# A change to a kernel

A Trainium2 kernel in raw Bass. Each change is traced through the code before it is run; then its result is given, and at the end why.

## The inputs

From the reference program:

~~~python
kernel_name = 'mk_conv_preact_d2_conv_nchw64_r2_cadf5b'
~~~

The reference program's inputs, by name, type and shape:

~~~text
x: float32 [8, 32, 128, 128]
L0_conv_depthwise_weights: float32 [32, 1, 3, 3]
L0_conv_pointwise_weights: float32 [32, 32, 1, 1]
L0_conv_attention_weights: float32 [32, 32]
L0_conv_global_attention_weight: float32 [32, 32]
L1_conv_w_off: float32 [64, 32, 3, 3]
L1_conv_w_conv: float32 [32, 32, 3, 3]
L1_conv_b_conv: float32 [32]
~~~

## The kernel

This version passes the check below. Parts that the changes do not touch are left out, as marked.

~~~python
import concourse.bass as bass
from concourse import mybir
# ... lines 3 to 8 stand in the diff
    NB, C, H, W = x.shape
    Q = C
    P = 4 * Q
    S = H // 2
    BL = H // 4
    WP = W + 2
    HQ, WQ = H // 2, W // 2
    WQP = WQ + 2
    KR = 8
    NK = HQ // KR
    NG = BL // 4
    CH = KR * WQ
# ... lines 21 to 30 stand in the diff
            return ctx.enter_context(nc.sbuf_tensor(name, shape, dt))
        def pb(name, shape):
            return ctx.enter_context(nc.psum_tensor(name, shape, fp32))
        def sem(name):
            return ctx.enter_context(nc.semaphore(name))
        x_pairs = sb("x_pairs", [P, S + 1, WP])
        x1_pairs = sb("x1_pairs", [P, S, WP])
        map_pairs = sb("map_pairs", [P, S, WP])
        x1_rows = [sb(f"x1_rows{n}", [P, BL, W]) for n in range(2)]
        x1_quads = sb("x1_quads", [P, HQ + 2, WQP])
        row_wts = [sb(f"row_wts{n}", [P, 2, KR, WQ]) for n in range(2)]
        col_wts = [sb(f"col_wts{n}", [P, KR, 2, WQ]) for n in range(2)]
        dv = [sb(f"dv{n}", [P, KR + 1, WQ]) for n in range(2)]
# ... lines 44 to 48 left out
        mapped = sb("mapped", [P, 4 * KR, WQ])
        w1_base = sb("w1_base", [P, 3, 2 * C])
        w1 = sb("w1", [P, 3, 2 * C])
        wo_base = sb("wo_base", [P, 3, P])
        wo = [sb(f"wo{n}", [P, 3, P]) for n in range(2)]
        w2_base = sb("w2_base", [P, 3, 2 * C])
        w2 = sb("w2", [P, 3, 2 * C])
        mean_x = sb("mean_x", [P, 1])
        mean_1 = [sb(f"mean_1{n}", [P, 1]) for n in range(2)]
        rstd_1 = [sb(f"rstd_1{n}", [P, 1]) for n in range(2)]
        rstd_x = sb("rstd_x", [P, 1])
        stats = sb("stats", [P, 10, 6])
        stats_c = side2[0:Q, 0:4, 0, 0:60].rearrange("p q (n s) -> p q n s", s=6)
        mv = sb("mv", [Q, 2])
# ... lines 63 to 69 stand in the diff
        conv_b_col = sb("conv_b_col", [P, 1])
        far = [sb(f"far{n}", [P, NK]) for n in range(2)]
        far_image = sb("far_image", [P, NB])
        flat = map_pairs[:, :, :].rearrange("p s w -> p (s w)")
        ident = flat[0:64, 0:64]
        centre_tap = sb("centre_tap", [P, 2 * C])
        ones = sb("ones", [P, 1])
        is_far = sb("is_far", [1, 1], mybir.dt.int32)
        source = x1_rows[1]
        coord = row_wts[0]
        grid = row_wts[1]
        index = dh[0][:, :, :].rearrange("p h w -> p (h w)")[:, 0:W]
# ... lines 82 to 101 left out
        c1_ps = [pb(f"c1_ps{n}", [P, 4 * W]) for n in range(2)]
        c2_ps = [pb(f"c2_ps{n}", [P, 4 * W]) for n in range(2)]
        s_load = sem("weights_loaded")
        s_setup = {e: sem(f"setup_{e}") for e in ("pool", "dve", "act", "pe")}
        x_loaded = sem("x_loaded")
        halo_x1 = [sem(f"x1_pairs_loaded{n}") for n in range(2)]
# ... lines 108 to 115 stand in the diff
        b1_summed = sem("b1_summed")
        bo_summed = sem("bo_summed")
# ... lines 118 to 121 left out
        conv1_done = sem("conv1_done")
# ... lines 123 to 127 left out
        centre_ready = sem("centre_ready")
# ... lines 129 to 131 left out
        out_ready = sem("out_ready")
# ... lines 133 to 139 left out
        source_used = sem("source_used")
        coord_ready = sem("coord_ready")
        hat_step = sem("hat_step")
# ... lines 143 to 151 stand in the diff
        def _(sp):
            sp.dma_start(w_off_sb, off_w.rearrange("o c a b -> o (c a b)")).then_inc(s_load, DMA)
            sp.dma_start(w_conv_sb, conv_w.rearrange("o c a b -> o (c a b)")).then_inc(s_load, DMA)
            sp.dma_start(pw_sb, pw_w.rearrange("o c a b -> o (c a b)")).then_inc(s_load, DMA)
            sp.dma_start(soft_in[:, 0, :], att_w).then_inc(s_load, DMA)
            sp.dma_start(soft_in[:, 1, :], glob_w).then_inc(s_load, DMA)
            for j in range(4):
                sp.dma_start(dw_sb[Q * j:Q * j + Q, :], dw_w.rearrange("c o a b -> c (o a b)")).then_inc(s_load, DMA)
                sp.dma_start(conv_b_col[Q * j:Q * j + Q, :],
                             conv_b.rearrange("(c o) -> c o", o=1)).then_inc(s_load, DMA)
            def load_x(i):
                for j in range(4):
                    lo, hi = (1 if j == 0 else 0), (S - 1 if j == 3 else S)
                    first = 2 * lo - 1 + j
                    rows = x[i, :, first:first + 2 * (hi - lo) - 1:2, :]
# ... lines 167 to 221 stand in the diff
            def turn(i, par, prev, nxt):
                if nxt:
                    wait_apart(conv1_done, 8 * (i + 1))
                    load_x(i + 1)
                wait_apart(x1_ready, 8 * (i + 1))
                if prev:
# ... lines 228 to 251 stand in the diff
            load_x(0)
            turn(0, 0, False, True)
            with sp.Fori(0, (NB - 2) // 2) as n:
                turn(2 * n + 1, 1, True, True)
# ... lines 256 to 268 stand in the diff
                    v = b + NB
                    wait_apart(conv1_done, 8 * v)
# ... lines 271 to 273 left out
                    for half in range(2):
                        move_x1_pairs(0, half)
# ... lines 276 to 282 stand in the diff
                                                 x1_rows[0][Q * r:Q * r + Q, 8 * band:8 * band + 8, :])\
# ... lines 284 to 295 stand in the diff
            pe.wait_ge(s_setup["dve"], 2)
            for t in range(TAPS):
# ... lines 298 to 302 left out
            nc.tensor.matmul(c1_ps[0][0:32, 0:32], soft_e[:, 1, :], ident[0:32, 0:32], start=True, stop=True)\
              .then_inc(s_setup["pe"], 1)
            pe.wait_ge(s_setup["dve"], 3)
            nc.tensor.matmul(c1_ps[1][0:32, 0:32], pw_sb, glob_t, start=True, stop=True).then_inc(s_setup["pe"], 1)
            pe.wait_ge(s_setup["dve"], 4)
            nc.tensor.matmul(c2_ps[0][:, 0:32], att_rep, pg, start=True, stop=True).then_inc(s_setup["pe"], 1)
            def conv_2rows(bank, weights, pairs, g):
                last = None
                for kx in range(3):
                    for t in range(2):
                        s = 8 * g + t
                        last = nc.tensor.matmul(bank[64 * t:64 * t + 64, :], weights[:, kx, :],
                                                pairs[:, s:s + 7:2, kx:kx + W], start=(kx == 0), stop=(kx == 2))
                return last
            def mean_sum(bank, col, weights, mean):
                last = None
                for t in range(2):
                    for kx in range(3):
                        last = nc.tensor.matmul(bank[64 * t:64 * t + 64, col:col + 1], weights[:, kx, :], mean[:, :],
                                                start=(kx == 0), stop=(kx == 2))
                return last
            def conv1(i, m):
                if m == 0:
                    pe.wait_ge(w1_ready, i + 1)
                    mean_sum(c1_ps[1], 0, w1, mean_x).then_inc(b1_summed, 1)
                if m == 1:
# ... lines 329 to 335 stand in the diff
                for kx in range(3):
                    last = nc.tensor.matmul(c1_ps[0][:, 0:1], wo[par][:, kx, :], mean_1[par][:, :],
                                            start=(kx == 0), stop=(kx == 2))
                last.then_inc(bo_summed, 1)
# ... lines 340 to 348 stand in the diff
                    conv_2rows(c2_ps[m % 2], w2, map_pairs, OUT_GROUPS[m]).then_inc(conv2_done, 1)
            def offsets(par, k):
                for n in range(2):
                    for kx in range(3):
                        s = KR * k + 4 * n
                        last = nc.tensor.matmul(off_ps[k % 2][:, CH * n:CH * n + CH], wo[par][:, kx, :],
                                                x1_pairs[:, s:s + 4, kx:kx + W], start=(kx == 0), stop=(kx == 2))
                last.then_inc(off_done, 1)
            def turn(i, par, prev, nxt):
                for k in range(NK):
# ... lines 359 to 365 stand in the diff
                        pe.wait_ge(off_used, NK * i + k - 1)
                    offsets(par, k)
                    if k == 0 and prev:
                        conv2(i - 1, 1)
                    if k == 2 and prev:
                        conv2(i - 1, 2)
                    if k == 3 and prev:
                        conv2(i - 1, 3)
                    if k == 6:
                        pe.wait_ge(w2_ready, i + 1)
                        mean_sum(c2_ps[0], 0, w2, mean_1[par]).then_inc(b2_summed, 1)
                        conv2(i, 0)
                    if 3 <= k <= 6 and nxt:
                        conv1(i + 1, 2 * (k - 3))
                        conv1(i + 1, 2 * (k - 3) + 1)
                if nxt:
                    offsets_bias(i + 1, 1 - par)
# ... lines 383 to 386 left out
            with pe.Fori(0, (NB - 2) // 2) as n:
                turn(2 * n + 1, 1, True, True)
                turn(2 * n + 2, 0, True, True)
            turn(NB - 1, 1, True, False)
            for n in (1, 2, 3):
                conv2(NB - 1, n)
            pe.wait_ge(far_ready, 1)
            nc.tensor.matmul(c1_ps[0][0:1, 0:NB], ones[:, :], far_image[:, :], start=True, stop=True)\
              .then_inc(far_summed, 1)
            pe.wait_ge(is_far_ready, 1)
            with pe.If(pe.value_load(is_far[0:1, 0:1], min_val=0, max_val=1) != 0):
                with pe.Fori(0, NB) as b:
                    v = b + NB
                    for m in range(NG):
                        conv1(v, m)
# ... lines 402 to 408 stand in the diff
                    pe.wait_ge(w2_ready, v + 1)
                    pe.wait_ge(out_ready, 8 * v)
                    mean_sum(c2_ps[0], 0, w2, mean_1[0]).then_inc(b2_summed, 1)
# ... lines 412 to 414 left out
        def _(act):
            act.wait_ge(s_setup["dve"], 1)
            for a in range(2):
# ... lines 418 to 431 stand in the diff
                                     ACT.Identity, bias=bias_1[:, :]).then_inc(x1_ready, 1)
            def offset_biases(i):
                act.wait_ge(bo_summed, i + 1)
                src = c1_ps[0][:, 0:1]
                act.activation(bias_o[:, 0:1], src, ACT.Copy, scale=-1.0)
                act.activation(bias_o[:, 1:2], src, ACT.Copy).then_inc(bo_ready, 1)
                act.wait_ge(bo_ready, i + 1)
            def weights(i, par, k, prev):
                act.wait_ge(off_done, NK * i + k + 1)
                if prev or k >= 2:
                    act.wait_ge(side_done, NK * i + k - 1)
                    act.wait_ge(centre_ready, NK * i + k - 1)
                dr = off_ps[k % 2][:, 0:2 * CH:2].rearrange("p (h w) -> p h w", h=KR)
                dc = off_ps[k % 2][:, 1:2 * CH:2].rearrange("p (h w) -> p h w", h=KR)
# ... lines 446 to 448 left out
                act.activation(col_wts[n][:, :, 0, :], dc, ACT.Relu, bias=bias_o[:, 1:2], scale=-1.0)
                act.activation(col_wts[n][:, :, 1, :], dc, ACT.Relu, bias=bias_o[:, 0:1]).then_inc(wts_ready, 1)
                act.wait_ge(wts_ready, NK * i + k + 1)
                act.activation(off_ps[n][:, :], off_ps[n][:, :], ACT.Abs, bias=bias_o[:, 0:1]).then_inc(abs_ready, 1)
                act.wait_ge(abs_ready, NK * i + k + 1)
# ... lines 454 to 460 stand in the diff
                    d0 = 1 - q // 2
                    act.activation(x1_quads[Q * q:Q * q + Q, dst, d0:d0 + WQ + 1],
                                   x1_quads[Q * q:Q * q + Q, src, d0:d0 + WQ + 1], ACT.Copy).then_inc(clamped, 1)
                act.wait_ge(clamped, 8 * i + 4 * part + 2)
                act.activation(x1_quads[0:64, lo:hi, 0:1], x1_quads[0:64, lo:hi, 1:2], ACT.Copy).then_inc(clamped, 1)
                act.activation(x1_quads[64:128, lo:hi, WQ + 1:WQ + 2], x1_quads[64:128, lo:hi, WQ:WQ + 1],
                               ACT.Copy).then_inc(clamped, 1)
            def turn(i, par, prev, nxt):
                for k in range(NK):
                    weights(i, par, k, prev)
                    if k in (0, 2):
                        clamp(i, k // 2)
                    if 3 <= k <= 6 and nxt:
                        x1_group(i + 1, 1 - par, 2 * (k - 3), prev)
                        x1_group(i + 1, 1 - par, 2 * (k - 3) + 1, prev)
                if nxt:
                    offset_biases(i + 1)
            for m in range(NG):
                x1_group(0, 0, m, False)
            offset_biases(0)
            turn(0, 0, False, True)
            with act.Fori(0, (NB - 2) // 2) as n:
                turn(2 * n + 1, 1, True, True)
                turn(2 * n + 2, 0, True, True)
            turn(NB - 1, 1, True, False)
            act.wait_ge(is_far_ready, 1)
            with act.If(act.value_load(is_far[0:1, 0:1], min_val=0, max_val=1) != 0):
# ... lines 488 to 494 stand in the diff
                    for k in range(NK):
                        act.wait_ge(off_done, NK * v + k + 1)
                        act.wait_ge(mapped_ready, NK * v + k)
                        for a in range(2):
                            d = off_ps[k % 2][:, a:2 * CH:2].rearrange("p (h w) -> p h w", h=KR)
                            last = act.activation(coord[:, a, :, :], d, ACT.Identity, bias=bias_o[:, 0:1])
                        last.then_inc(off_used, 1)
        @block.gpsimd
# ... lines 503 to 509 stand in the diff
            pool.affine_select(out=ident, in_=ident, compare_op=ALU.not_equal, fill=1.0, base=0,
                               pattern=[[-1, 64]], channel_multiplier=1).then_inc(s_setup["pool"], 1)
# ... lines 512 to 521 stand in the diff
                    ins.then_inc(pool_step, 1)
                def settle(apart=False):
                    pool.wait_ge(pool_step, pool_base + POOL_STEPS * i + steps[0])
                    if apart:
                        pool.sem_inc(pool_step, 1)
                        steps[0] += 1
                for k in range(NK):
                    if k in (0, NK // 2 - 1):
                        pool.wait_ge(clamped, 8 * i + (4 if k == 0 else 8))
                    n = k % 2
                    r0 = KR * k
                    if prev or k >= 2:
                        pool.wait_ge(side_done, NK * i + k - 1)
                        pool.wait_ge(mapped_ready, NK * i + k - 1)
                    step(pool.tensor_tensor(dv[n][:, :, :], x1_quads[:, r0 + 1:r0 + KR + 2, 1:WQ + 1],
                                            x1_quads[:, r0:r0 + KR + 1, 1:WQ + 1], ALU.subtract))
                    step(pool.tensor_tensor(dh[n][:, :, :], x1_quads[:, r0:r0 + KR + 2, 1:WQ + 2],
                                            x1_quads[:, r0:r0 + KR + 2, 0:WQ + 1], ALU.subtract))
                    settle()
                    pool.tensor_tensor(dhv[n][:, :, :], dh[n][:, 1:KR + 2, :], dh[n][:, 0:KR + 1, :],
                                       ALU.subtract).then_inc(maps_ready, 1)
                    pool.wait_ge(wts_ready, NK * i + k + 1)
                    step(pool.tensor_tensor(centre[n][:, :, :], row_wts[n][:, 1, :, :], dv[n][:, 0:KR, :], ALU.mult))
                    settle()
                    below = dv[n][:, 1:KR + 1, :]
                    step(pool.tensor_tensor(below, row_wts[n][:, 0, :, :], below, ALU.mult))
                    settle()
                    step(pool.tensor_tensor(centre[n][:, :, :], below, centre[n][:, :, :], ALU.subtract))
# ... lines 550 to 566 stand in the diff
                          allow_small_or_imprecise_dtypes=True).then_inc(grid_ready, 1)
                for wh in range(2):
                    for hh in range(2):
                        q = slice(Q * (2 * wh + hh), Q * (2 * wh + hh) + Q)
                        pool.wait_ge(grid_ready, 1 + 2 * (2 * wh + hh))
                        pool.iota(grid[q, 0, :, :], pattern=[[1, KR], [0, WQ]], base=HQ * hh, channel_multiplier=0,
# ... lines 573 to 581 stand in the diff
            base = [0]
            def step(ins):
                steps[0] += 1
                return ins.then_inc(dve_step, 1)
            def settle(apart=False):
                dve.wait_ge(dve_step, base[0] + steps[0])
                if apart:
                    dve.sem_inc(dve_step, 1)
                    steps[0] += 1
            dve.wait_ge(s_load, 13 * DMA)
# ... lines 592 to 597 left out
            dve.tensor_scalar(soft_m, soft_r, -1.0, None, ALU.mult).then_inc(s_setup["dve"], 1)
# ... lines 599 to 609 left out
            dve.memset(x_pairs[0:Q, 0:1, :], 0.0).then_inc(s_setup["dve"], 1)
            dve.wait_ge(s_setup["pe"], 1)
            dve.tensor_copy(glob_t, c1_ps[0][0:32, 0:32]).then_inc(s_setup["dve"], 1)
            dve.wait_ge(s_setup["pe"], 2)
            dve.tensor_copy(pg, c1_ps[1][0:32, 0:32]).then_inc(s_setup["dve"], 1)
            dve.wait_ge(s_setup["pe"], 3)
            step(dve.tensor_copy(mix_t, c2_ps[0][:, 0:32]))
            settle()
            for rp in range(2):
                for ky in range(3):
                    j = rp + ky
                    p = slice(Q * j, Q * j + Q)
                    for kx in range(3):
                        step(dve.tensor_scalar(w1_base[p, kx, C * rp:C * rp + C], mix_t[p, :],
                                               dw_sb[p, 3 * ky + kx:3 * ky + kx + 1], None, ALU.mult))
                    step(dve.tensor_copy(
                        wo_base[p, :, 2 * C * rp:2 * C * rp + 2 * C].rearrange("p x (o c) -> p x o c", o=2),
                        off_ps[0][p, 192 * ky:192 * ky + 192].rearrange("p (x c o) -> p x o c", x=3, o=2)))
                    step(dve.tensor_copy(w2_base[p, :, C * rp:C * rp + C],
# ... lines 629 to 644 stand in the diff
            def pads(pairs, mean):
                step(dve.tensor_copy(pairs[:, 0:S, 0:WP:WP - 1], mean[:, :].unsqueeze(2).broadcast_to([P, S, 2])))
                step(dve.tensor_copy(pairs[0:Q, 0, 1:W + 1], mean[0:Q, :].broadcast_to([Q, W])))
                step(dve.tensor_copy(pairs[3 * Q:P, S - 1, 1:W + 1], mean[3 * Q:P, :].broadcast_to([Q, W])))
            def x_stats(i):
                dve.wait_ge(x_loaded, 5 * DMA * (i + 1))
                step(dve.bn_stats(stats[:, 0, :], x_pairs[:, 0, 1:W + 1]))
                step(dve.bn_stats(stats[:, 1, :], x_pairs[:, 2:7:2, 1:W + 1]))
                for g in range(1, NG):
                    step(dve.bn_stats(stats[:, g + 1, :], x_pairs[:, 8 * g:8 * g + 7:2, 1:W + 1]))
# ... lines 655 to 672 stand in the diff
                    dve.wait_ge(off_done, NK * i)
                pads(x1_pairs, mean_1[par])
                settle()
                dve.tensor_scalar(wo[par][:, :, :], wo_base[:, :, :], rstd_1[par][:, :], None, ALU.mult)\
                   .then_inc(wo_ready, 1)
            def prepare_conv2(i, par):
                pads(map_pairs, mean_1[par])
                settle()
                dve.tensor_scalar(w2[:, :, :], w2_base[:, :, :], rstd_1[par][:, :], None, ALU.mult)\
# ... lines 682 to 686 left out
            def add_conv2(i, par, n):
                for m in range(*OUT_STEPS[n]):
                    g = OUT_GROUPS[m]
                    rows = x1_rows[par][:, 4 * g:4 * g + 4, :]
                    dve.wait_ge(conv2_done, 8 * i + m + 1)
                    dve.scalar_tensor_tensor(rows, c2_ps[m % 2][:, :].rearrange("p (b w) -> p b w", b=4), bias_2[:, :],
                                             rows, ALU.add, ALU.add).then_inc(out_ready, 1)
            def deform(i, k):
# ... lines 695 to 705 left out
                step(dve.tensor_tensor(side[:, :, :, :], both_sides(dhv[n][:, 1:KR + 1, 0:WQ]),
                                       twice(row_wts[n][:, 0, :, :]), ALU.mult))
                step(dve.tensor_tensor(side2[:, :, :, :], both_sides(dhv[n][:, 0:KR, 0:WQ]),
                                       twice(row_wts[n][:, 1, :, :]), ALU.mult))
                settle()
                step(dve.tensor_tensor(side[:, :, :, :], side[:, :, :, :], side2[:, :, :, :], ALU.subtract))
                settle()
                step(dve.tensor_tensor(side[:, :, :, :], side[:, :, :, :], both_sides(dh[n][:, 1:KR + 1, 0:WQ]),
                                       ALU.add))
                settle()
                dve.tensor_tensor(side[:, :, :, :], side[:, :, :, :], col_wts[n][:, :, :, :], ALU.mult)\
                   .then_inc(side_done, 1)
                dve.wait_ge(side_done, NK * i + k + 1)
# ... lines 719 to 727 stand in the diff
            def turn(i, par, prev, nxt):
                for k in range(NK):
                    if k == 0 and nxt:
                        x_stats(i + 1)
                    if k == 1 and prev:
                        add_conv2(i - 1, 1 - par, 1)
                    if k == 2 and prev:
                        dve.wait_ge(off_used, NK * i)
                        step(dve.reduce_max(far_image[:, bass.ds(i - 1, 1)], far[1 - par][:, :], AX))
                    if k == 3 and prev:
                        add_conv2(i - 1, 1 - par, 2)
                    if k == 4:
                        if prev:
                            add_conv2(i - 1, 1 - par, 3)
                        prepare_conv2(i, par)
                    if k >= 4 and nxt:
                        x1_stats(i + 1, 1 - par, 2 * (k - 4))
                        x1_stats(i + 1, 1 - par, 2 * (k - 4) + 1)
                    if k == 6:
                        conv2_bias(i)
                    if k == 7:
                        add_conv2(i, par, 0)
                        if nxt:
                            x1_norm(i + 1, 1 - par)
                    deform(i, k)
            def fill(upto):
                assert steps[0] <= upto, (steps[0], upto)
                if steps[0] < upto:
                    dve.sem_inc(dve_step, upto - steps[0])
# ... lines 757 to 773 left out
            dve.wait_ge(off_used, NK * NB)
            dve.reduce_max(far_image[:, NB - 1:NB], far[1][:, :], AX).then_inc(far_ready, 1)
            dve.wait_ge(far_summed, 1)
            dve.reduce_max(far_image[0:1, 0:1], c1_ps[0][0:1, 0:NB], AX).then_inc(far_ready, 1)
            dve.wait_ge(far_ready, 2)
            dve.tensor_scalar(is_far[:, :], far_image[0:1, 0:1], 0.0, None, ALU.is_gt).then_inc(is_far_ready, 1)
            def hat(c, source_index, at):
                dve.tensor_scalar(neg_hat[:, :, :], c, source_index, None, ALU.subtract).then_inc(hat_step, 1)
                dve.wait_ge(hat_step, at + 1)
                dve.scalar_tensor_tensor(dist[:, :, :], neg_hat[:, :, :], -1.0, neg_hat[:, :, :],
                                         ALU.mult, ALU.max).then_inc(hat_step, 1)
                dve.wait_ge(hat_step, at + 2)
                dve.tensor_scalar(neg_hat[:, :, :], dist[:, :, :], -1.0, 0.0, ALU.add, ALU.min).then_inc(hat_step, 1)
                dve.wait_ge(hat_step, at + 3)
            def general_chunk(b, k):
                v = b + NB
                total = mapped[:, KR * (k % 4):KR * (k % 4) + KR, :]
# ... lines 791 to 797 stand in the diff
                step(dve.tensor_scalar(coord[:, 1, :, :], coord[:, 1, :, :], 0.0, float(W - 1), ALU.max, ALU.min))
                settle()
                step(dve.tensor_scalar(coord[:, 0, :, :], coord[:, 0, :, :], float(H - 1), None, ALU.min))
                step(dve.memset(total, 0.0))
                settle()
                for band in range(NS):
# ... lines 804 to 810 stand in the diff
                            at = at_row + 1 + col * 4
                            dve.wait_ge(hat_step, at)
                            hat(coord[:, 1, :, :], index[:, bass.ds(col, 1)], at)
                            dve.scalar_tensor_tensor(row_sum, neg_hat[:, :, :], source[:, row, bass.ds(col, 1)],
                                                     row_sum, ALU.mult, ALU.add).then_inc(hat_step, 1)
                        at_end = at_row + 1 + 4 * W
                        dve.wait_ge(hat_step, at_end)
                        hat(coord[:, 0, :, :], index[:, bass.ds(row + 32 * band, 1)], at_end)
# ... lines 819 to 830 stand in the diff
                    base[0] = general_base + GENERAL_STEPS * b
                    steps[0] = 0
                    x_stats(v)
                    for m in range(NG):
                        x1_stats(v, 0, m)
                    x1_norm(v, 0)
                    dve.wait_ge(out_ready, 8 * v)
# ... lines 838 to 864 left out
~~~

## The check

Each version is built for the chip and then run in the instruction-level simulator with its race detector on. The run must end, and the outputs must be finite and agree with the reference within bounds. A version can fail by a data race, a semaphore race, a deadlock, NaN or inf, wrong values, a read of memory that it has not written, or a refusal by the build. The simulator fills memory that was never written with NaN and refuses most reads of bytes that still belong to an earlier tile.

## Change 1, to the kernel above

~~~diff
--- before.py
+++ after.py
@@ -3,6 +3,7 @@
 from contextlib import ExitStack
 def deformable_preact_kernel(nc, x, dw_w, pw_w, att_w, glob_w, off_w, conv_w, conv_b, out):
     fp32 = mybir.dt.float32
+    int32 = mybir.dt.int32
     ALU = mybir.AluOpType
     ACT = mybir.ActivationFunctionType
     AX = mybir.AxisListType.X
@@ -21,10 +22,11 @@
     TAPS = 9
     EPS = 1e-5
     DMA = 16
+    MAP_DMAS = 12
+    STORES = 4
     OUT_GROUPS = [0, 1, 5, 2, 6, 3, 7, 4]
     OUT_STEPS = [(0, 1), (1, 3), (3, 5), (5, 8)]
-    STORE_BLOCKS = [[(0, 8), (20, 24)], [(8, 20), (24, 32)]]
-    GROUPS = [0, 1, 5, 2, 3, 4, 6, 7]
+    STORE_BLOCKS = [(0, 8), (8, 32)]
     ctx = ExitStack()
     with ctx:
         def sb(name, shape, dt=fp32):
@@ -63,7 +65,7 @@
         var_eps = sb("var_eps", [Q, 1])
         rs = sb("rs", [Q, 1])
         minus_one = sb("minus_one", [P, 1])
-        minus_half = sb("minus_half", [Q, 1])
+        newton = sb("newton", [Q, 1])
         bias_1 = sb("bias_1", [P, 1])
         bias_o = sb("bias_o", [P, 2])
         bias_2 = sb("bias_2", [P, 1])
@@ -108,8 +110,6 @@
         quad_x1 = [sem(f"x1_quads_loaded{n}") for n in range(2)]
         map_moved = [sem(f"map_moved{n}") for n in range(4)]
         stored = [sem(f"stored{n}") for n in range(2)]
-        var_ready = sem("var_ready")
-        rs_ready = sem("rs_ready")
         w1_ready = sem("w1_ready")
         wo_ready = sem("wo_ready")
         w2_ready = sem("w2_ready")
@@ -143,9 +143,9 @@
         sp_step = sem("sp_step")
         dve_step = sem("dve_step")
         pool_step = sem("pool_step")
-        DVE_STEPS = 136
+        DVE_STEPS = 168
         POOL_STEPS = 72
-        GENERAL_STEPS = 136
+        GENERAL_STEPS = 200
         NS = H // 32
         block = ctx.enter_context(nc.Block())
         @block.sync
@@ -167,55 +167,57 @@
                     sp.dma_start(x_pairs[Q * j:Q * j + Q, lo:hi, 1:W + 1], rows).then_inc(x_loaded, DMA)
                 sp.dma_start(x_pairs[0:Q, S:S + 1, 1:W + 1], x[i, :, H - 1:H, :]).then_inc(x_loaded, DMA)
             def move_x1_pairs(par, half):
-                for j in range(4):
-                    for odd in range(2):
-                        r = (2 * odd - 1 + j) % 4
-                        shift = (2 * odd - 1 + j) // 4
-                        lo, hi = half * BL // 2, (half + 1) * BL // 2
-                        if lo + shift < 0:
-                            lo = 1
-                        if hi + shift > BL:
-                            hi = BL - 1
-                        sp.dma_start(x1_pairs[Q * j:Q * j + Q, 2 * lo + odd:2 * (hi - 1) + odd + 1:2, 1:W + 1],
-                                     x1_rows[par][Q * r:Q * r + Q, lo + shift:hi + shift, :])\
-                          .then_inc(halo_x1[half], DMA)
-            def move_x1_quads(par, part):
+                lo, hi = half * BL // 2, (half + 1) * BL // 2
+                for odd in range(2):
+                    src, dst = (slice(0, 3 * Q), slice(Q, P)) if odd == 0 else (slice(Q, P), slice(0, 3 * Q))
+                    sp.dma_start(x1_pairs[dst, 2 * lo + odd:2 * hi - 1 + odd:2, 1:W + 1],
+                                 x1_rows[par][src, lo:hi, :]).then_inc(halo_x1[half], DMA)
+                a = max(lo, 1)
+                sp.dma_start(x1_pairs[0:Q, 2 * a:2 * hi - 1:2, 1:W + 1],
+                             x1_rows[par][3 * Q:P, a - 1:hi - 1, :]).then_inc(halo_x1[half], DMA)
+                e = min(hi, BL - 1)
+                sp.dma_start(x1_pairs[3 * Q:P, 2 * lo + 1:2 * e:2, 1:W + 1],
+                             x1_rows[par][0:Q, lo + 1:e + 1, :]).then_inc(halo_x1[half], DMA)
+            def move_x1_quads(half):
                 for wh in range(2):
                     for hh in range(2):
-                        lo, hi = ((-1, HQ // 2 - 2) if part == 0 else (HQ // 2 - 1, HQ))
+                        lo, hi = ((-1, HQ // 2 - 2) if half == 0 else (HQ // 2 - 1, HQ))
                         lo = max(lo, 0) if hh == 0 else lo
                         hi = min(hi, HQ - 1) if hh == 1 else hi
                         c0, c1 = (0, WQ + 1) if wh == 0 else (WQ - 1, W)
                         d0 = 1 if wh == 0 else 0
                         q = 2 * wh + hh
-                        for r in range(4):
-                            a = lo + (r - lo) % 4
-                            n = (hi - a) // 4 + 1
-                            b = (HQ * hh + a) // 4
-                            sp.dma_start(x1_quads[Q * q:Q * q + Q, a + 1:a + 4 * n - 2:4, d0:d0 + c1 - c0],
-                                         x1_rows[par][Q * r:Q * r + Q, b:b + n, c0:c1])\
-                              .then_inc(quad_x1[part], DMA)
-            def move_mapped(dc):
+                        for odd in range(2):
+                            a = lo + (odd - lo) % 2
+                            n = (hi - a) // 2 + 1
+                            slot = (HQ * hh + a) // 2
+                            sp.dma_start(x1_quads[Q * q:Q * q + Q, a + 1:a + 2 * n:2, d0:d0 + c1 - c0],
+                                         x1_pairs[Q + Q * odd:2 * Q + Q * odd, slot:slot + n, 1 + c0:1 + c1])\
+                              .then_inc(quad_x1[half], DMA)
+            def move_mapped(i, dc):
                 base = 2 * KR * (dc % 2)
                 for wh in range(2):
                     for hh in range(2):
                         q = 2 * wh + hh
-                        for j in range(4):
-                            a = (j + 1) % 2
-                            s = (HQ * hh + 2 * KR * dc + a + 1 - j) // 2
-                            n = KR
-                            if s < 0:
-                                a, s, n = a + 2, s + 1, n - 1
-                            if s + n > S:
-                                n -= 1
-                            sp.dma_start(map_pairs[Q * j:Q * j + Q, s:s + n, 1 + WQ * wh:1 + WQ * wh + WQ],
-                                         mapped[Q * q:Q * q + Q, base + a:base + a + 2 * n - 1:2, :])\
+                        s = (HQ * hh + 2 * KR * dc) // 2
+                        for odd in range(2):
+                            sp.dma_start(map_pairs[Q + Q * odd:2 * Q + Q * odd, s:s + KR, 1 + WQ * wh:1 + WQ * wh + WQ],
+                                         mapped[Q * q:Q * q + Q, base + odd:base + 2 * KR - 1 + odd:2, :])\
                               .then_inc(map_moved[dc], DMA)
+                wait_apart(map_moved[dc], MAP_DMAS * DMA * i + 8 * DMA)
+                for hh in range(2):
+                    s = (HQ * hh + 2 * KR * dc) // 2
+                    a = max(s, 1)
+                    e = min(s + KR, S - 1)
+                    sp.dma_start(map_pairs[3 * Q:P, a - 1:s + KR - 1, 1:W + 1],
+                                 map_pairs[Q:2 * Q, a:s + KR, 1:W + 1]).then_inc(map_moved[dc], DMA)
+                    sp.dma_start(map_pairs[0:Q, s + 1:e + 1, 1:W + 1],
+                                 map_pairs[2 * Q:3 * Q, s:e, 1:W + 1]).then_inc(map_moved[dc], DMA)
             def store(i, par, half):
-                for b, e in STORE_BLOCKS[half]:
-                    for r in range(4):
-                        rows = out[i].rearrange("c (b r) w -> c b r w", r=4)[:, b:e, r, :]
-                        sp.dma_start(rows, x1_rows[par][Q * r:Q * r + Q, b:e, :]).then_inc(stored[half], DMA)
+                b, e = STORE_BLOCKS[half]
+                image = out[i].rearrange("c (b r) w -> c b r w", r=4)
+                for r in range(4):
+                    sp.dma_start(image[:, b:e, r, :], x1_rows[par][Q * r:Q * r + Q, b:e, :]).then_inc(stored[half], DMA)
             def wait_apart(sem_, value):
                 sp.wait_ge(sem_, value)
                 sp.sem_inc(sp_step, 1)
@@ -228,24 +230,26 @@
                     wait_apart(off_done, NK * (i - 1) + NK // 2)
                 move_x1_pairs(par, 0)
                 if prev:
-                    wait_apart(centre_ready, NK * (i - 1) + NK // 2)
-                move_x1_quads(par, 0)
-                if prev:
                     wait_apart(off_done, NK * i)
                 move_x1_pairs(par, 1)
                 if prev:
+                    wait_apart(centre_ready, NK * (i - 1) + NK // 2)
+                for half in range(2):
+                    wait_apart(halo_x1[half], 4 * DMA * (i + 1))
+                move_x1_quads(0)
+                if prev:
                     wait_apart(centre_ready, NK * i)
-                move_x1_quads(par, 1)
+                move_x1_quads(1)
                 if prev:
                     wait_apart(mapped_ready, NK * i)
-                    move_mapped(3)
-                    wait_apart(out_ready, 8 * (i - 1) + 3)
+                    move_mapped(i, 3)
+                    wait_apart(out_ready, 8 * (i - 1) + 2)
                     store(i - 1, 1 - par, 0)
                     wait_apart(conv2_done, 8 * i)
                 sp.wait_ge(s_setup["dve"], 5)
                 for dc in range(3):
                     wait_apart(mapped_ready, NK * i + 2 * dc + 2)
-                    move_mapped(dc)
+                    move_mapped(i, dc)
                     if dc == 1 and prev:
                         wait_apart(out_ready, 8 * i)
                         store(i - 1, 1 - par, 1)
@@ -256,13 +260,13 @@
                 turn(2 * n + 2, 0, True, True)
             turn(NB - 1, 1, True, False)
             sp.wait_ge(mapped_ready, NK * NB)
-            move_mapped(3)
-            sp.wait_ge(out_ready, 8 * (NB - 1) + 3)
+            move_mapped(NB - 1, 3)
+            sp.wait_ge(out_ready, 8 * (NB - 1) + 2)
             store(NB - 1, 1, 0)
             sp.wait_ge(out_ready, 8 * NB)
             store(NB - 1, 1, 1)
             for half in range(2):
-                sp.wait_ge(stored[half], 8 * DMA * NB)
+                sp.wait_ge(stored[half], STORES * DMA * NB)
             sp.wait_ge(is_far_ready, 1)
             with sp.If(sp.value_load(is_far[0:1, 0:1], min_val=0, max_val=1) != 0):
                 with sp.Fori(0, NB) as b:
@@ -276,7 +280,7 @@
                     wait_apart(conv2_done, 8 * v)
                     for k in range(NK):
                         for band in range(NS):
-                            wait_apart(source_used, NK * NS * b + NS * k + band)
+                            wait_apart(source_used, NK * NS * b + NS * k + band + 1)
                             for q in range(4):
                                 for r in range(4):
                                     sp.dma_start(source[Q * q:Q * q + Q, r:BL:4, :],
@@ -284,12 +288,12 @@
                                       .then_inc(source_loaded, DMA)
                         if k % 2 == 1:
                             wait_apart(mapped_ready, NK * v + k + 1)
-                            move_mapped(k // 2)
+                            move_mapped(v, k // 2)
                     wait_apart(out_ready, 8 * v + 8)
                     for half in range(2):
                         store(b, 0, half)
                     for half in range(2):
-                        wait_apart(stored[half], 8 * DMA * (v + 1))
+                        wait_apart(stored[half], STORES * DMA * (v + 1))
         @block.tensor
         def _(pe):
             pe.wait_ge(s_setup["pool"], 2)
@@ -329,7 +333,7 @@
                     pe.wait_ge(b1_ready, i + 1)
                 if m >= 2:
                     pe.wait_ge(x1_ready, 8 * i + m - 1)
-                conv_2rows(c1_ps[m % 2], w1, x_pairs, GROUPS[m]).then_inc(conv1_done, 1)
+                conv_2rows(c1_ps[m % 2], w1, x_pairs, m).then_inc(conv1_done, 1)
             def offsets_bias(i, par):
                 pe.wait_ge(wo_ready, i + 1)
                 pe.wait_ge(x1_ready, 8 * i + 8)
@@ -340,9 +344,9 @@
             def conv2(i, n):
                 if n == 0:
                     pe.wait_ge(b2_ready, i + 1)
-                    pe.wait_ge(map_moved[0], 16 * DMA * (i + 1))
+                    pe.wait_ge(map_moved[0], MAP_DMAS * DMA * (i + 1))
                 if n <= 2:
-                    pe.wait_ge(map_moved[n + 1], 16 * DMA * (i + 1))
+                    pe.wait_ge(map_moved[n + 1], MAP_DMAS * DMA * (i + 1))
                 for m in range(*OUT_STEPS[n]):
                     if m >= 2:
                         pe.wait_ge(out_ready, 8 * i + m - 1)
@@ -359,7 +363,7 @@
                     if k == 0:
                         pe.wait_ge(bo_ready, i + 1)
                     if k % 4 == 0:
-                        pe.wait_ge(halo_x1[k // 4], 8 * DMA * (i + 1))
+                        pe.wait_ge(halo_x1[k // 4], 4 * DMA * (i + 1))
                     if k >= 2:
                         pe.wait_ge(off_used, NK * i + k - 1)
                     elif prev:
@@ -402,7 +406,7 @@
                     offsets_bias(v, 0)
                     pe.wait_ge(bo_ready, v + 1)
                     for half in range(2):
-                        pe.wait_ge(halo_x1[half], 8 * DMA * (v + 1))
+                        pe.wait_ge(halo_x1[half], 4 * DMA * (v + 1))
                     for k in range(NK):
                         pe.wait_ge(off_used, NK * v + k - 1)
                         offsets(0, k)
@@ -418,14 +422,14 @@
                 nc.scalar.activation(soft_e[:, a, :], soft_in[:, a, :], ACT.Exp, bias=soft_m[:, a:a + 1],
                                      accum_out=soft_s[:, a:a + 1]).then_inc(s_setup["act"], 1)
             def x1_group(i, par, m, prev):
-                g = GROUPS[m]
+                g = m
                 if m == 0:
                     act.wait_ge(b1_summed, i + 1)
                     nc.scalar.activation(bias_1[:, :], c1_ps[1][:, 0:1], ACT.Identity, bias=mean_x[:, :],
                                          scale=-1.0).then_inc(b1_ready, 1)
                     act.wait_ge(b1_ready, i + 1)
-                if prev and m in (0, 3):
-                    act.wait_ge(stored[m // 3], 8 * DMA * (i - 1))
+                if prev and m in (0, 2):
+                    act.wait_ge(stored[m // 2], STORES * DMA * (i - 1))
                 act.wait_ge(conv1_done, 8 * i + m + 1)
                 nc.scalar.activation(x1_rows[par][:, 4 * g:4 * g + 4, :],
                                      c1_ps[m % 2][:, :].rearrange("p (b w) -> p b w", b=4),
@@ -454,7 +458,7 @@
                 act.activation(off_ps[n][:, :], off_ps[n][:, :], ACT.Relu, bias=minus_one[:, :],
                                accum_out=far[par][:, k:k + 1]).then_inc(off_used, 1)
             def clamp(i, part):
-                act.wait_ge(quad_x1[part], 16 * DMA * (i + 1))
+                act.wait_ge(quad_x1[part], 8 * DMA * (i + 1))
                 lo, hi = (0, HQ // 2) if part == 0 else (HQ // 2, HQ + 2)
                 dst, src = (0, 1) if part == 0 else (HQ + 1, HQ)
                 for q in ((0, 2) if part == 0 else (1, 3)):
@@ -488,7 +492,7 @@
                 with act.Fori(0, NB) as b:
                     v = b + NB
                     for half in range(2):
-                        act.wait_ge(stored[half], 8 * DMA * v)
+                        act.wait_ge(stored[half], STORES * DMA * v)
                     for m in range(NG):
                         x1_group(v, 0, m, False)
                     offset_biases(v)
@@ -503,7 +507,6 @@
         def _(pool):
             pool.memset(ident, 0.0).then_inc(pool_step, 1)
             pool.memset(centre_tap[:, :], 0.0).then_inc(pool_step, 1)
-            pool.memset(minus_half[:, :], -0.5)
             pool.memset(minus_one[:, :], -1.0)
             pool.memset(ones[:, :], 1.0)
             pool.wait_ge(pool_step, 2)
@@ -512,10 +515,7 @@
             pool.affine_select(out=centre_tap[:, :], in_=centre_tap[:, :], compare_op=ALU.not_equal, fill=1.0,
                                base=-Q, pattern=[[-1, 2 * C]], channel_multiplier=1).then_inc(s_setup["pool"], 1)
             pool_base = 2
-            def rsqrt(n):
-                pool.wait_ge(var_ready, n)
-                nc.gpsimd.tensor_tensor(rs[:, :], var_eps[:, :], minus_half[:, :], ALU.pow).then_inc(rs_ready, 1)
-            def turn(i, prev, nxt):
+            def turn(i, prev):
                 steps = [0]
                 def step(ins):
                     steps[0] += 1
@@ -550,17 +550,13 @@
                     settle()
                     pool.tensor_tensor(centre[n][:, :, :], x1_quads[:, r0 + 1:r0 + KR + 1, 1:WQ + 1],
                                        centre[n][:, :, :], ALU.add).then_inc(centre_ready, 1)
-                    if nxt and k in (0, 7):
-                        rsqrt(2 * i + 3 + (k == 7))
                 assert steps[0] <= POOL_STEPS
                 pool.sem_inc(pool_step, POOL_STEPS - steps[0])
-            rsqrt(1)
-            rsqrt(2)
-            turn(0, False, True)
+            turn(0, False)
             with pool.Fori(0, (NB - 2) // 2) as n:
-                turn(2 * n + 1, True, True)
-                turn(2 * n + 2, True, True)
-            turn(NB - 1, True, False)
+                turn(2 * n + 1, True)
+                turn(2 * n + 2, True)
+            turn(NB - 1, True)
             pool.wait_ge(is_far_ready, 1)
             with pool.If(pool.value_load(is_far[0:1, 0:1], min_val=0, max_val=1) != 0):
                 pool.iota(index, pattern=[[1, W]], base=0, channel_multiplier=0,
@@ -573,9 +569,6 @@
                                   allow_small_or_imprecise_dtypes=True).then_inc(grid_ready, 1)
                         pool.iota(grid[q, 1, :, :], pattern=[[0, KR], [1, WQ]], base=WQ * wh, channel_multiplier=0,
                                   allow_small_or_imprecise_dtypes=True).then_inc(grid_ready, 1)
-                with pool.Fori(0, NB) as b:
-                    rsqrt(2 * b + 2 * NB + 1)
-                    rsqrt(2 * b + 2 * NB + 2)
         @block.vector
         def _(dve):
             steps = [0]
@@ -629,16 +622,26 @@
                                          off_ps[1][p, 96 * ky:96 * ky + 96].rearrange("p (x c) -> p x c", x=3)))
             settle()
             dve.sem_inc(s_setup["dve"], 1)
-            def norm(n_stats, mean, rstd, n_rs):
+            def norm(n_stats, mean, rstd):
                 for q in range(4):
                     step(dve.tensor_copy(stats_c[:, q, 0:n_stats, :], stats[Q * q:Q * q + Q, 0:n_stats, :]))
                 settle(apart=True)
                 step(dve.bn_aggr(mv[:, :], stats_c[:, :, 0:n_stats, :]))
                 settle()
-                dve.tensor_scalar(var_eps[:, :], mv[:, 1:2], EPS, None, ALU.add).then_inc(var_ready, 1)
+                step(dve.tensor_scalar(var_eps[:, :], mv[:, 1:2], EPS, None, ALU.add))
                 for q in range(4):
                     step(dve.tensor_copy(mean[Q * q:Q * q + Q, :], mv[:, 0:1]))
-                dve.wait_ge(rs_ready, n_rs)
+                settle()
+                step(dve.tensor_scalar(rs[:, :].bitcast(int32), var_eps[:, :].bitcast(int32), -0.5,
+                                       float(0x5f3759df), ALU.mult, ALU.add))
+                for _ in range(4):
+                    settle()
+                    step(dve.tensor_scalar(newton[:, :], rs[:, :], rs[:, :], var_eps[:, :], ALU.mult, ALU.mult))
+                    settle()
+                    step(dve.tensor_scalar(newton[:, :], newton[:, :], -0.5, 1.5, ALU.mult, ALU.add))
+                    settle()
+                    step(dve.tensor_tensor(rs[:, :], rs[:, :], newton[:, :], ALU.mult))
+                settle()
                 for q in range(4):
                     step(dve.tensor_copy(rstd[Q * q:Q * q + Q, :], rs[:, :]))
                 settle()
@@ -655,18 +658,18 @@
                 settle()
                 step(dve.bn_stats(stats[0:Q, 0, :], x_pairs[0:Q, S, 1:W + 1]))
                 settle()
-                norm(NG + 1, mean_x, rstd_x, 2 * i + 1)
+                norm(NG + 1, mean_x, rstd_x)
                 pads(x_pairs, mean_x)
                 step(dve.tensor_scalar(w1[:, :, :], w1_base[:, :, :], rstd_x[:, :], None, ALU.mult))
                 settle()
                 dve.tensor_tensor(w1[:, 1, :], w1[:, 1, :], centre_tap[:, :], ALU.add).then_inc(w1_ready, 1)
             def x1_stats(i, par, m):
-                g = GROUPS[m]
+                g = m
                 dve.wait_ge(x1_ready, 8 * i + m + 1)
                 step(dve.bn_stats(stats[:, m, :], x1_rows[par][:, 4 * g:4 * g + 4, :]))
             def x1_norm(i, par):
                 settle()
-                norm(NG, mean_1[par], rstd_1[par], 2 * i + 2)
+                norm(NG, mean_1[par], rstd_1[par])
                 if isinstance(i, int) and i == 0:
                     pass
                 else:
@@ -719,9 +722,9 @@
                 dve.wait_ge(centre_ready, NK * i + k + 1)
                 ring = mapped[:, KR * (k % 4):KR * (k % 4) + KR, :]
                 if k >= 4:
-                    dve.wait_ge(map_moved[k // 2 - 2], 16 * DMA * (i + 1))
+                    dve.wait_ge(map_moved[k // 2 - 2], MAP_DMAS * DMA * (i + 1))
                 elif not (isinstance(i, int) and i == 0):
-                    dve.wait_ge(map_moved[k // 2 + 2], 16 * DMA * i)
+                    dve.wait_ge(map_moved[k // 2 + 2], MAP_DMAS * DMA * i)
                 step(dve.tensor_tensor(ring, centre[n][:, :, :], side[:, :, 0, :], ALU.subtract))
                 settle()
                 dve.tensor_tensor(ring, ring, side[:, :, 1, :], ALU.add).then_inc(mapped_ready, 1)
@@ -791,7 +794,7 @@
                 first = base[0] + steps[0]
                 dve.wait_ge(off_used, NK * v + k + 1)
                 if k >= 4:
-                    dve.wait_ge(map_moved[k // 2 - 2], 16 * DMA * (v + 1))
+                    dve.wait_ge(map_moved[k // 2 - 2], MAP_DMAS * DMA * (v + 1))
                 step(dve.tensor_tensor(coord[:, :, :, :], coord[:, :, :, :], grid[:, :, :, :], ALU.add))
                 settle()
                 step(dve.tensor_scalar(coord[:, 0, :, :], coord[:, 0, :, :], float(KR * k), 0.0, ALU.add, ALU.max))
@@ -804,7 +807,7 @@
                     dve.wait_ge(source_loaded, 16 * DMA * (NK * NS * b + NS * k + band + 1))
                     step(dve.memset(dist[:, 0:1, 0:1], 0.0))
                     with dve.Fori(0, 32) as row:
-                        at_row = (((b * NK + k) * NS + band) * 32 + row) * (4 * W + 6)
+                        at_row = (((b * NK + k) * NS + band) * 32 + row) * (4 * W + 6) + 1
                         dve.wait_ge(hat_step, at_row)
                         dve.memset(row_sum, 0.0).then_inc(hat_step, 1)
                         with dve.Fori(0, W) as col:
@@ -819,12 +822,14 @@
                         dve.tensor_tensor(term, neg_hat[:, :, :], row_sum, ALU.mult).then_inc(hat_step, 1)
                         dve.wait_ge(hat_step, at_end + 4)
                         dve.tensor_tensor(total, total, term, ALU.add).then_inc(hat_step, 1)
-                    dve.wait_ge(hat_step, (((b * NK + k) * NS + band) * 32 + 32) * (4 * W + 6))
+                    dve.wait_ge(hat_step, (((b * NK + k) * NS + band) * 32 + 32) * (4 * W + 6) + 1)
                     dve.sem_inc(source_used, 1)
                 dve.sem_inc(mapped_ready, 1)
             dve.wait_ge(is_far_ready, 1)
             with dve.If(dve.value_load(is_far[0:1, 0:1], min_val=0, max_val=1) != 0):
                 dve.wait_ge(grid_ready, 9)
+                dve.sem_inc(source_used, 1)
+                dve.sem_inc(hat_step, 1)
                 general_base = start + DVE_STEPS * NB
                 with dve.Fori(0, NB) as b:
                     v = b + NB
~~~

### Trace

1. Hunks in order.
- Constants: `int32`, `MAP_DMAS = 12`, `STORES = 4`; `STORE_BLOCKS` is reshaped, `GROUPS` goes.
- `minus_half` becomes `newton` [Q,1]; semaphores `var_ready` and `rs_ready` go.
- `DVE_STEPS` 136 to 168, `GENERAL_STEPS` 136 to 200.
- `move_x1_pairs`: 4 DMAs per half on `halo_x1`.
- `move_x1_quads(half)`: source is now `x1_pairs`, 8 DMAs on `quad_x1`.
- `move_mapped(i, dc)`: 8 DMAs, a wait, 4 DMAs within `map_pairs`, all on `map_moved[dc]`.
- `store`: 4 DMAs per half.
- SP turn: waits reordered, new halo waits, `move_mapped(i, 3)`, `out_ready` +2. SP tail and general path are adapted.
- PE, Act: group order is plain, thresholds rescaled.
- Pool: `rsqrt` goes. DVE: inverse root by Newton steps.
- `source_used` and `hat_step` get an offset of 1.

2. Sizes: the constants 8 groups, `NK = HQ // KR` and `NG = BL // 4` fit H=128: BL=32, S=64, HQ=64, NK=8; Q=32.

3. Does `move_x1_pairs` place the right rows? `load_x` gives pair block j, slot s the row 2s-1+j; `x1_rows` block r, index b holds row 4b+r. For odd=0, slot 2b, j=1..3 takes r=j-1: source 0:96, destination 32:128. For odd=1, j=0..2 takes r=j+1: source 32:128, destination 0:96. For j=0 at even slots, row 4b-1 is r=3, b-1, with a=max(lo,1). For j=3 at odd slots, row 4b+4 is r=0, b+1, with e=min(hi,31). Half 0: slots 2..30 take 15 rows from a-1=0..14; counts match. Four DMAs give 4·16 per image, as `halo_x1[k // 4], 4 * DMA * (i + 1)` asks.

4. Does `move_x1_quads` read the right rows? Blocks 1 and 2 hold rows 2s and 2s+1, so odd picks parity. hh=1, half 0: lo=-1, odd=1 gives a=-1, slot 63//2=31, row 63, destination row 0. Correct. Eight DMAs agree with `quad_x1[part], 8 * DMA * (i + 1)`. The bytes exist first: `wait_apart(halo_x1[half], 4 * DMA * (i + 1))` runs for both halves.

5. Can the next image overwrite `x1_pairs` while these reads run? Before leaving turn i, SP waits for `mapped_ready` NK*i+6. That needs Pool's centre for k=5, and at k=3 Pool waited on `clamped` 8*i+8, which Act reaches only after both `quad_x1` counts. The chain closes. The pads of `x1_pairs` touch columns 0 and W+1, row 0 of block 0 and the last row of block 3; the quad reads take blocks 1 and 2, columns 1..W. Disjoint.

6. `move_mapped`, data first. Block 1 slot a is row 2a, which is block 3 slot a-1; block 2 slot s is row 2s+1, block 0 slot s+1. Both match. First-phase bytes are read by the second phase on the same queue; the Trainium skill's DMA page says one queue does not order a read after a write and that the completion semaphore must be waited on. The wait in between is meant for that: `wait_apart(map_moved[dc], MAP_DMAS * DMA * i + 8 * DMA)`. Is the i it receives the image being moved?

7. Counts for dc=0..2. In turn i the loop `for dc in range(3): ... move_mapped(i, dc)` moves image i. Before it `map_moved[dc]` is 192·i; eight DMAs add 128; the wait asks 192·i+128. Met. Four more make 192·(i+1), as PE and DVE expect.

8. Counts for dc=3. Turn 0 never moves dc=3, since its loop ends at 2 and `prev` is False. Turn i with `prev` runs `wait_apart(mapped_ready, NK * i)`, which is the completion of image i-1, then `move_mapped(i, 3)`. So this call moves image i-1's last chunk but passes i. Turn 1: `map_moved[3]` starts at 0; eight DMAs bring it to 128. The wait asks 192·1+128=320. Who else raises `map_moved[3]`? In the printed code only `move_mapped` does, on the SP queue, and its other four DMAs for this chunk stand behind this very wait. SP stops at 128 against 320.

9. Does anything free it? PE's `conv2(0, 2)` waits for `map_moved[3]` at 192, DVE's k=2 of image 1 waits `map_moved[k // 2 + 2], MAP_DMAS * DMA * i`, also 192. Both stay behind SP. The tail's `move_mapped(NB - 1, 3)` names the right image but is never reached. A middle trip i=5 would have the same gap of 192.

10. Does execution get as far as turn 1? Turn 0 moves dc=0..2 only, whose counts step 7 closed; `deform` k=4..7 waits on `map_moved[0]` and `[1]` at 192. SP's earlier turn-1 waits are `off_done` 8, `centre_ready` 4 and 8, and the halo counts at 128, all produced by image 0's work or by SP's own DMAs. So the hang is reached.

11. Newton change: `tensor_scalar` on an int32 view computes in fp32 (the VectorE page: integer operands are converted, exact below 2^24), so the guess loses low bits only, and four iterations repair it. Each dependent step has a `settle()`. One `norm` gains 14 steps, two gain 28, and the constant gains 32. `newton` and `rs` are written before being read. `minus_half` has no printed reader left, and `var_ready`'s and `rs_ready`'s printed waits are gone with it.

12. Stores and groups: half 0 is rows 0..8, groups 0 and 1, the first two of `OUT_GROUPS`, so `out_ready` +2 is right. Act's waits at m=0 and m=2 match the blocks. Four DMAs per half match `STORES`.

13. General path: `source_used` and `hat_step` each start at 1 and every printed threshold moves by 1. `move_mapped(v, k // 2)` there names its own image. Lines 271 to 273 are left out.

14. Weighing: no refusal by the build and no race was found ahead of turn 1. The wait for 320 in `move_mapped(i, 3)` cannot be met on any schedule, because its remaining increments lie behind it. The forecast is a deadlock, with SP waiting on `map_moved[3]` in the second image.

Verdict before the run: it deadlocks (chance of passing: 3 in 100).

### Result

The version deadlocked.

~~~text
DeadlockException: Deadlock detected!
simulate(): machine quiescent with 7 timeline(s) still parked — deadlock:
  Core 0: SP waits for an instruction of its own.
  The program has branches, so an instruction said to be still to come may never run.
  Core 0: SP is stuck at I-253 (EventSemaphore, just before kernel.py:212): map_moved3 (Sem113) is 128 and must be >= 320. SP I-240 (DMACopy, kernel.py:204) adds 16 on each pass of its loop, and SP is stuck in that loop at I-253; 59 more instructions would add to it.
  Core 0: DVE is stuck at I-4688 (TensorTensor, kernel.py:728): map_moved3 (Sem113) is 128 and must be >= 192. SP I-240 (DMACopy, kernel.py:204) adds 16 on each pass of its loop, and SP is stuck in that loop at I-253; 59 more instructions would add to it.
  Core 0: PE is stuck at I-1810 (RegisterAlu, just before kernel.py:318): map_moved3 (Sem113) is 128 and must be >= 192. SP I-240 (DMACopy, kernel.py:204) adds 16 on each pass of its loop, and SP is stuck in that loop at I-253; 59 more instructions would add to it.
  Core 0: ACT is stuck at I-2858 (EventSemaphore, just before kernel.py:451): off_done (Sem127) is 11 and must be >= 12. PE I-1771 (Matmult, kernel.py:358) adds 1 on each pass of its loop, and PE is stuck in that loop at I-1810; 31 more instructions would add to it.
  Core 0: PL is stuck at I-3544 (TensorTensor, kernel.py:544): wts_ready (Sem129) is 11 and must be >= 12. ACT I-2805 (Activation, kernel.py:454) adds 1 on each pass of its loop, and ACT is stuck in that loop at I-2858; 23 more instructions would add to it.
~~~

## Trying a fix

Step 8 found it: SP's turn 1 passes its own `i` to `move_mapped(i, 3)`, although the chunk belongs to image 0. Hence SP's `map_moved3` is 128 and must be >= 320, where 128 is due. DVE and PE, at >= 192, wait for the four copies behind it.

~~~diff
--- before.py
+++ after.py
@@ -243,5 +243,5 @@
                 if prev:
                     wait_apart(mapped_ready, NK * i)
-                    move_mapped(i, 3)
+                    move_mapped(i - 1, 3)
                     wait_apart(out_ready, 8 * (i - 1) + 2)
                     store(i - 1, 1 - par, 0)
~~~

In turn i the wait becomes 192*(i-1)+128, which the first eight copies meet; four more give the 192*i that PE and DVE ask. Calls for dc 0 to 2, the tail and the general path already name their own image. No count or space changes. The risk is a fault that the deadlock hid after image 1's start: a race over `map_pairs` or `x1_pairs`, or one in left-out lines. The orderings recounted from printed code hold, so a pass is expected. Chance of passing: 86 in 100.

The patched version passed the check.

The pass confirms that `move_mapped(i - 1, 3)` cures the deadlock: chunk 3 waits for its own image's count. It keeps the inner wait, adds no order and gives up nothing of the change; no other printed call needs mending, since the rest name their own image. The pass does not show whether the general path ran, no run tested the other hunks alone, and the patched version was not run on a chip.

## Why change 1 failed

The rule comes from the code's arithmetic: a wait for a count must be reachable from increments that do not themselves stand behind it. Before the change this call could not hang in this way, because `move_mapped(dc)` had neither an image argument nor an inner wait. The repair keeps the second phase ordered after the first. A chip would hang on the same unreachable count (not run).

The trace in hindsight. Steps 8 and 9 decided it and hold. Step 10 is false in one list: "SP's earlier turn-1 waits are `off_done` 8, `centre_ready` 4 and 8, and the halo counts at 128". It leaves out `conv1_done` 16, `x1_ready` 16, `off_done` 4 and `mapped_ready` 8. The result shows SP past all of them, so its conclusion holds. Recounted and right: 14 added steps per `norm`, 28 for two against 32; 8 quad DMAs per half; 192 per image. The patched version's pass settles the main path's count doubts; whether the general path of step 13 ran is not shown.

To carry over. When a helper gains an image index for a semaphore threshold inside it, check every call, above all a pipelined one that handles the previous image's chunk, and compute the count at its first trip.
